# PSUM layout of the block-0 forward spectra, and the spectral products that read it

A Trainium2 kernel in raw Bass, reviewed for correctness before it was run.

## The reference

~~~python
import numpy as np
import jax
import jax.numpy as jnp
def _softmax(x, axis=-1):
    return jax.nn.softmax(x, axis=axis)
def _gelu(x):
    return jax.nn.gelu(x, approximate=True)
def _silu(x):
    return jax.nn.silu(x)
def _sigmoid(x):
    return jax.nn.sigmoid(x)
def _layernorm(x, axis=-1, eps=1e-05):
    m = jnp.mean(x, axis=axis, keepdims=True)
    v = jnp.var(x, axis=axis, keepdims=True)
    return (x - m) / jnp.sqrt(v + eps)
def _scatter_add(tgt, idx, src, axis=0):
    return tgt.at[idx].add(src)
def _segment_sum(src, seg, n):
    return jax.ops.segment_sum(src, seg, n)
kernel_name = 'mk_seq_preln_d1_jaxref_r8_d2c7a4'
def setup_inputs(seed: int=0):
    np.random.seed(seed)
    _w = jnp.asarray
    def _L0_attn_setup():
        import jax, jax.numpy as jnp
        import numpy as np
        key = jax.random.key(seed)
        kx, kt = jax.random.split(key)
        b, n, d = (4, 512, 128)
        x = jax.random.normal(kx, (b, n, d), dtype=jnp.float32)
        t = jax.random.normal(kt, (n, d), dtype=jnp.float32)
        return {'x': x, 't': t}
    _L0_attn_in = _L0_attn_setup()
    def _L0_ffn_setup():
        import jax, jax.numpy as jnp
        import numpy as np
        D = 128
        N_EXP = 8
        TOP_K = 1
        key = jax.random.key(seed)
        ks = jax.random.split(key, 7)
        s = 0.02
        return {'x': jax.random.normal(ks[0], (4, 256, D), jnp.float32), 'gate_w': jax.random.normal(ks[1], (D, N_EXP), jnp.float32) * s, 'gate_b': jnp.zeros((N_EXP,), jnp.float32), 'w1': jax.random.normal(ks[2], (N_EXP, D, 4 * D), jnp.float32) * s, 'b1': jnp.zeros((N_EXP, 4 * D), jnp.float32), 'w2': jax.random.normal(ks[3], (N_EXP, 4 * D, D), jnp.float32) * s, 'b2': jnp.zeros((N_EXP, D), jnp.float32)}
    _L0_ffn_in = _L0_ffn_setup()
    _d = {'L0_attn_x': _L0_attn_in['x'], 'L0_attn_t': _L0_attn_in['t'], 'L0_ffn_gate_w': _L0_ffn_in['gate_w'], 'L0_ffn_gate_b': _L0_ffn_in['gate_b'], 'L0_ffn_w1': _L0_ffn_in['w1'], 'L0_ffn_b1': _L0_ffn_in['b1'], 'L0_ffn_w2': _L0_ffn_in['w2'], 'L0_ffn_b2': _L0_ffn_in['b2']}
    _x0 = _d['L0_attn_x']
    _d['L0_attn_x'] = jax.random.normal(jax.random.fold_in(jax.random.key(seed), 1), (4, 512, 128), dtype=_x0.dtype)
    del _x0
    return _d
def reference(L0_attn_x, L0_attn_t, L0_ffn_gate_w, L0_ffn_gate_b, L0_ffn_w1, L0_ffn_b1, L0_ffn_w2, L0_ffn_b2):
    def _L0_attn_ref(x, t):
        import jax, jax.numpy as jnp
        import numpy as np
        b, n, d = x.shape
        L = 2 * n
        xf = jnp.fft.rfft(x.astype(jnp.float32), n=L, axis=1)
        tf = jnp.fft.rfft(t.astype(jnp.float32), n=L, axis=0)
        y = jnp.fft.irfft(xf * tf[None], n=L, axis=1)[:, :n, :]
        return y.astype(x.dtype)
    def _L0_ffn_ref(x, gate_w, gate_b, w1, b1, w2, b2):
        import jax, jax.numpy as jnp
        import numpy as np
        D = 128
        N_EXP = 8
        TOP_K = 1
        b, s, d = x.shape
        xf = x.reshape(-1, d)
        logits = xf @ gate_w + gate_b
        pb = jax.nn.softmax(logits, axis=-1)
        _, idx = jax.lax.top_k(pb, TOP_K)
        sel = jnp.any(idx[:, :, None] == jnp.arange(N_EXP)[None, None, :], axis=1)
        weights = pb * sel
        def expert_step(acc, params):
            w1e, b1e, w2e, b2e, wgt = params
            h = jax.nn.gelu(xf @ w1e + b1e, approximate=False)
            y = h @ w2e + b2e
            return (acc + wgt[:, None] * y, None)
        out0 = jnp.zeros_like(xf)
        out, _ = jax.lax.scan(expert_step, out0, (w1, b1, w2, b2, weights.T))
        return out.reshape(b, s, d)
    x = L0_attn_x
    x = x + _L0_attn_ref(_layernorm(x, axis=-1), L0_attn_t)
    x = x + _L0_ffn_ref(_layernorm(x, axis=-1), L0_ffn_gate_w, L0_ffn_gate_b, L0_ffn_w1, L0_ffn_b1, L0_ffn_w2, L0_ffn_b2)
    return x
_drawn_inputs = setup_inputs
def setup_inputs(seed=0):
    import zlib
    import numpy as np
    out = dict(_drawn_inputs(seed))
    spreads = {'L0_ffn_gate_b': (0.0, 0.8), 'L0_ffn_b1': (0.0, 0.8), 'L0_ffn_b2': (0.0, 2.0)}
    factors = {'L0_ffn_gate_w': 8.0, 'L0_ffn_w1': 8.0, 'L0_ffn_w2': 8.0}
    for name, (base, spread) in spreads.items():
        noise = np.random.default_rng([zlib.crc32(name.encode()), seed]).standard_normal(out[name].shape)
        drawn = base * np.exp(spread * noise) if base else spread * noise
        out[name] = jnp.asarray(drawn.astype(out[name].dtype))
    for name, factor in factors.items():
        out[name] = (out[name] * factor).astype(out[name].dtype)
    return out
~~~

## The kernel before

This version failed with a data race:

~~~text
PsumBankConflict: PSUM bank conflict (core 0): DVE READ(ps) and the earlier PE WRITE(ps) both use PSUM bank 0, partitions 0-31, and nothing orders them: the earlier instruction is PE instruction #26 and engine DVE is only synchronized with PE instructions through #20. Two engines may not access one 2048-byte PSUM bank within the same 32-partition quadrant at the same time, reads included and whether or not their bytes overlap (here partitions 0-127 on PE and 0-127 on DVE): the bank is one single-ported RAM per partition and the hardware does not arbitrate. On trn2 the NEFF runs to completion and NRT reports TRAINIUM_NC_ERROR_TYPE_PSUM_COLLISION (NRT_EXEC_COMPLETED_WITH_ERR, code 1004), a colliding read can return corrupted data and a colliding Activation or DVE write is mostly dropped; measured for every pairing of a PE write, an Activation read or write and a DVE read or write in one block, clean across quadrants and across banks. Order the two with a semaphore wait, or put them on different banks. (neuron-cc's scheduler fences such pairs, in a pass concourse does not run; Tile serializes the accesses to each PSUM bank.)
Prior Instruction I-2918 :  PE Matmult out=[dt.float32@ps_set+256:[[4096, 128], [1, 256]]] in=[dt.float32@xn_set+768:[[2048, 128], [1, 256]], dt.float32@fwd_sb_set+512:[[1024, 128], [1, 128]]] start_tensor_calc=False stop_tensor_calc=True tile_size=(128, 128) tile_position=(0, 0)  update:S[x_spec]++1
[cut]
~~~

~~~python
from contextlib import ExitStack
import concourse.bass as bass
from concourse import mybir
P = 128
ALU = mybir.AluOpType
ACT = mybir.ActivationFunctionType
F32 = mybir.dt.float32
I32 = mybir.dt.int32
U32 = mybir.dt.uint32
AX_X = mybir.AxisListType.X
B, N, D = 4, 512, 128
BLK = 2
S = N // BLK // P
KT = N // 2 // P
G = BLK * B * S
NE = 8
FF = 512
C = FF // P
TILES = G + NE - 1
EPS = 1e-5
ROW = D + 4
RSTD, NMR, WGT, TOK = D, D + 1, D + 2, D + 3
REGION = B * N + P
BLANK = NE * REGION
HG = G // BLK
NOB = 4
M_ID, M_RANK, M_ALT, M_PICK, M_CARRY = 0, P, 2 * P, 2 * P + 2, 2 * P + 2 + NE * HG
M_IOTA = M_CARRY + NE * HG
M_REG = M_IOTA + TILES * NE
M_COLS = M_REG + NE
def build(nc, x, taps, gate_w, gate_b, w1, b1, w2, b2, fwd, inv, misc, tok, out):
    with ExitStack() as ctx:
        def sb(name, shape, dt=F32):
            return ctx.enter_context(nc.sbuf_tensor(name, shape, dt))
        def sem(name):
            return ctx.enter_context(nc.semaphore(name))
        x_sb = sb("x_sb", [P, BLK, B, S, D])
        xn = sb("xn", [P, BLK, S, B, D])
        t_sb = sb("t_sb", [P, BLK, S, D])
        fwd_sb = sb("fwd_sb", [P, S, KT, 2, P])
        inv_sb = sb("inv_sb", [P, KT, 2, S, P])
        misc_sb = sb("misc_sb", [P, M_COLS])
        ones_sb = sb("ones_sb", [P, P])
        tok_sb = sb("tok_sb", [P, G], I32)
        gw_sb = sb("gw_sb", [P, NE])
        gb_sb = sb("gb_sb", [P, NE])
        w1_sb = sb("w1_sb", [P, NE, FF])
        w2_sb = sb("w2_sb", [P, NE, C, D])
        b1_sb = sb("b1_sb", [P, NE, C])
        b2_sb = sb("b2_sb", [P, NE, D])
        st = sb("st", [P, G, 6])
        mv = sb("mv", [P, G, 2])
        var = sb("var", [P, G])
        half = sb("half", [P, G])
        rstd = sb("rstd", [P, G])
        nmr = sb("nmr", [P, G])
        ts = sb("ts", [P, KT, BLK, 2, D])
        k0i = sb("k0i", [P, KT, 2, D])
        k1r = sb("k1r", [P, KT, D])
        k1i = sb("k1i", [P, KT, 2, D])
        pr = sb("pr", [P, KT, 3, 2, 2, N])
        ya = sb("ya", [P, KT, BLK, 2, N])
        rows = sb("rows", [P, G, ROW])
        xT = sb("xT", [P, G, P])
        df, ex, sc, oh, cum, pos = (sb(n, [P, NE, HG]) for n in ("df", "ex", "sc", "oh", "cum", "pos"))
        m8 = sb("m8", [P, 3, HG])
        first = sb("first", [P, BLK + 1, NE])
        cnt = sb("cnt", [P, NE])
        cnti = sb("cnti", [P, 2, NE], I32)
        ends = sb("ends", [P, 3, NE])
        freei = sb("freei", [P, NE], I32)
        slot = sb("slot", [P, G], U32)
        cmp = sb("cmp", [P, 3, TILES, NE])
        ecnt = sb("ecnt", [P, 2, TILES])
        eidx = sb("eidx", [P, TILES], I32)
        tfirst = sb("tfirst", [P, TILES], I32)
        blank = sb("blank", [P, ROW])
        xs = sb("xs", [P, TILES, ROW])
        xsn = sb("xsn", [P, 2, D])
        xsT = sb("xsT", [P, 2, P])
        wst = sb("wst", [P, 2, C, P])
        hT = sb("hT", [P, 2, C, P])
        yb = sb("yb", [P, 2, D])
        ob = sb("ob", [P, NOB, D])
        ib = sb("ib", [P, NOB, 1], U32)
        warm = sb("warm", [P, 2])
        ps = ctx.enter_context(nc.psum_tensor("ps", [P, 8, 512], F32))
        scratch = nc.dram_tensor("scratch", [BLANK + P, ROW], F32)
        x_in = [[sem(f"x_in{k}{h}") for h in range(2)] for k in range(BLK)]
        t_in, fwd_in, inv_in, misc_in, tok_in = (sem(n) for n in ("t_in", "fwd_in", "inv_in", "misc_in", "tok_in"))
        gate_in, w1_in, w2_in, b1_in, b2_in = (sem(n) for n in ("gate_in", "w1_in", "w2_in", "b1_in", "b2_in"))
        dve_step = sem("dve_step")
        pool_step = sem("pool_step")
        ones_set = sem("ones_set")
        half_set = sem("half_set")
        blank_set, blank_out = sem("blank_set"), sem("blank_out")
        free_row, region_set = sem("free_row"), sem("region_set")
        var_done, rstd_done, nmr_done = sem("var_done"), sem("rstd_done"), sem("nmr_done")
        xn_act, xn_dve = sem("xn_act"), sem("xn_dve")
        t_spec, t_copied, k0_done = sem("t_spec"), sem("t_copied"), sem("k0_done")
        x_spec, prods, y_spec, y_conv = sem("x_spec"), sem("prods"), sem("y_spec"), sem("y_conv")
        sums = sem("sums")
        tok_set = sem("tok_set")
        xt_psum, xt_done, logits = sem("xt_psum"), sem("xt_done"), sem("logits")
        df_done, ex_done, oh_done, cum_done, ranked = (sem(n) for n in ("df_done", "ex_done", "oh_done", "cum_done", "ranked"))
        free_done, blanks_out, tfirst_done = sem("free_done"), sem("blanks_out"), sem("tfirst_done")
        eidx_done, slot_done, rows_out = sem("eidx_done"), sem("slot_done"), sem("rows_out")
        xs_in = [sem(f"xs_in{n}") for n in range(TILES)]
        xsn_done, xsT_psum, xsT_done = sem("xsn_done"), sem("xsT_psum"), sem("xsT_done")
        wst_done, h_psum, h_done = sem("wst_done"), sem("h_psum"), sem("h_done")
        y_psum, yb_done, o_done = sem("y_psum"), sem("yb_done"), sem("o_done")
        o_out = [sem(f"o_out{n}") for n in range(NOB)]
        xng = xn.rearrange("p k s b d -> p (k s b) d")
        ident = misc_sb[:, M_ID:M_ID + P]
        rank_w = misc_sb[:, M_RANK:M_RANK + P]
        alt, nalt = misc_sb[:, M_ALT:M_ALT + 1], misc_sb[:, M_ALT + 1:M_ALT + 2]
        pick = misc_sb[:, M_PICK:M_PICK + NE * HG]
        carry = misc_sb[:, M_CARRY:M_CARRY + NE * HG]
        iota = misc_sb[0:1, M_IOTA:M_REG].rearrange("p (t e) -> p t e", e=NE)
        region = misc_sb[:, M_REG:M_COLS]
        lg_ps = ps[:, 0, 0:NE * HG]
        rank_ps = ps[:, 1, 0:NE * HG]
        tot_ps = ps[:, 1, NE * HG:NE * HG + NE]
        def x_group(g):
            k, s, b = g // HG, g // B % S, g % B
            return x_sb[:, k, b, s, :]
        def halves(a, k, h):
            return a.rearrange("p (k s h b) -> p k h s b", k=BLK, s=S, h=2)[:, k, h]
        def flat(a):
            return a.rearrange("p e g -> p (e g)")
        def by_group(a):
            return a.rearrange("p e g -> p g e")
        def all_e(a):
            return a.unsqueeze(1).to_broadcast([P, NE, HG])
        block = ctx.enter_context(nc.Block())
        @block.sync
        def _(sp):
            xv = x.rearrange("b (k p s) d -> k p b (s d)", k=BLK, s=S)
            def load_x(k, h):
                sp.dma_start(x_sb[:, k, 2 * h:2 * h + 2].rearrange("p b s d -> p b (s d)"),
                             xv[k, :, 2 * h:2 * h + 2, :]).then_inc(x_in[k][h], 16)
            load_x(0, 0)
            sp.dma_start(fwd_sb.rearrange("p a b c d -> p (a b c d)"), fwd).then_inc(fwd_in, 16)
            load_x(0, 1)
            load_x(1, 0)
            load_x(1, 1)
            sp.dma_start(inv_sb.rearrange("p a b c d -> p (a b c d)"), inv).then_inc(inv_in, 16)
            sp.dma_start(w1_sb[:], w1.rearrange("e d f -> d e f")).then_inc(w1_in, 16)
            sp.dma_start(w2_sb.rearrange("p e c d -> p e (c d)"),
                         w2.rearrange("e (p c) d -> p e (c d)", c=C)).then_inc(w2_in, 16)
            sp.wait_ge(blank_set, 2)
            sp.dma_start(scratch[BLANK:BLANK + P, :], blank[:]).then_inc(blanks_out, 16)
            sp.wait_ge(free_done, 1)
            for e in range(NE):
                r = sp.value_load(freei[0:1, e:e + 1], min_val=0, max_val=BLANK - P)
                sp.dma_start(scratch[bass.ds(r, P), :], blank[:]).then_inc(blanks_out, 16)
            sp.wait_ge(tfirst_done, 1)
            sp.wait_ge(blanks_out, 16 * (NE + 1))
            sp.wait_ge(rows_out, 16 * G)
            for t in range(TILES):
                r = sp.value_load(tfirst[0:1, t:t + 1], min_val=0, max_val=BLANK)
                sp.dma_start(xs[:, t, :], scratch[bass.ds(r, P), :]).then_inc(xs_in[t], 16)
        @block.scalar
        def _(act):
            act.dma_start(t_sb.rearrange("p k s d -> p k (s d)"),
                          taps.rearrange("(k p s) d -> p k (s d)", k=BLK, s=S)).then_inc(t_in, 16)
            act.dma_start(misc_sb[:], misc).then_inc(misc_in, 16)
            act.dma_start(tok_sb[:], tok).then_inc(tok_in, 16)
            act.dma_start(gw_sb[:], gate_w).then_inc(gate_in, 16)
            act.dma_start(gb_sb[0:1, :], gate_b.partition_broadcast(1)).then_inc(gate_in, 16)
            act.dma_start(b1_sb[:], b1.rearrange("e (p c) -> p e c", c=C)).then_inc(b1_in, 16)
            act.dma_start(b2_sb.rearrange("p e d -> p (e d)"),
                          b2.rearrange("e d -> (e d)").partition_broadcast(P)).then_inc(b2_in, 16)
            def normalize(src, g, scale, bias):
                nc.scalar.activation(xng[:, g, :], src, ACT.Identity, bias=bias, scale=scale).then_inc(xn_act, 1)
            for k in range(BLK):
                for h in range(2):
                    act.wait_ge(nmr_done, 2 * k + h + 1)
                    for g in range(k * HG + 2 * h, k * HG + 2 * h + 2):
                        normalize(x_group(g), g, rstd[:, g:g + 1], nmr[:, g:g + 1])
                    if k == 0 and h == 1:
                        for kt in range(KT):
                            act.wait_ge(t_spec, kt + 1)
                            nc.scalar.activation(ts[:, kt].rearrange("p k r d -> p (k r d)"), ps[:, 6 + kt, :],
                                                 ACT.Copy).then_inc(t_copied, 1)
            def gate_exp(k):
                act.wait_ge(df_done, k + 1)
                nc.scalar.activation(flat(ex), flat(df), ACT.Exp).then_inc(ex_done, 1)
            act.wait_ge(x_spec, 3 * BLK * KT)
            for c in range(BLK * S):
                if c == S:
                    gate_exp(0)
                act.wait_ge(nmr_done, 2 * BLK + c + 1)
                for g in range(B * c, B * c + 2):
                    normalize(rows[:, g, 0:D], g, rows[:, g, RSTD:RSTD + 1], rows[:, g, NMR:NMR + 1])
                act.wait_ge(xt_psum, c + 1)
                nc.scalar.activation(xT[:, B * c:B * c + B, :].rearrange("p g d -> p (g d)"),
                                     ps[:, 4 + c, :], ACT.Copy).then_inc(xt_done, 1)
            gate_exp(1)
            act.wait_ge(half_set, 1)
            nc.scalar.activation(warm[:, 0:1], half[:, 0:1], ACT.Gelu)
            act.wait_ge(b1_in, 16)
            act.wait_ge(eidx_done, 1)
            def step(t, par):
                e = act.value_load(eidx[0:1, t:t + 1], min_val=0, max_val=NE - 1)
                act.wait_ge(h_psum, t + 1)
                if t >= 2:
                    act.wait_ge(y_psum, t - 1)
                for c in range(C):
                    last = nc.scalar.activation(hT[:, par % 2, c, :], ps[:, 2 + par % 2, c * P:(c + 1) * P], ACT.Gelu,
                                                bias=b1_sb[:, bass.ds(e, 1), c])
                last.then_inc(h_done, 1)
            for t in range(TILES):
                step(t, t % 4)
        @block.gpsimd
        def _(pool):
            nc.gpsimd.memset(ones_sb[:], 1.0).then_inc(ones_set, 1)
            nc.gpsimd.memset(half[:], -0.5).then_inc(half_set, 1)
            nc.gpsimd.memset(blank[:, 0:TOK], 0.0).then_inc(blank_set, 1)
            nc.gpsimd.memset(blank.bitcast(I32)[:, TOK:TOK + 1], B * N).then_inc(blank_set, 1)
            pool.wait_ge(half_set, 1)
            for k in range(BLK):
                for h in range(2):
                    pool.wait_ge(var_done, 2 * k + h + 1)
                    nc.gpsimd.tensor_tensor(halves(rstd, k, h), halves(var, k, h), halves(half, k, h), ALU.pow
                                            ).then_inc(rstd_done, 1)
            for kt in range(KT):
                pool.wait_ge(t_copied, kt + 1)
                nc.gpsimd.tensor_scalar(k0i[:, kt, 0, :], ts[:, kt, 0, 1, :], -1.0, 1.0, ALU.mult, ALU.mult).then_inc(k0_done, 1)
                nc.gpsimd.tensor_scalar(k0i[:, kt, 1, :], ts[:, kt, 0, 1, :], 1.0, 1.0, ALU.mult, ALU.mult).then_inc(k0_done, 1)
            pool.wait_ge(tok_in, 16)
            nc.gpsimd.tensor_copy(rows.bitcast(I32)[:, :, TOK], tok_sb[:]).then_inc(tok_set, 1)
            for n, (kt, term) in enumerate(((0, 0), (1, 0), (0, 1), (1, 1))):
                pool.wait_ge(prods, n + 1)
                nc.gpsimd.tensor_tensor(ya[:, kt, term], pr[:, kt, term, 0], pr[:, kt, term, 1], ALU.add
                                        ).then_inc(y_spec if term == 0 else sums, 1)
            pool.wait_ge(prods, 5)
            nc.gpsimd.tensor_tensor(pr[:, 0, 2, 0], pr[:, 0, 2, 0], pr[:, 0, 2, 1], ALU.add).then_inc(sums, 1)
            def inv_sqrt(c):
                pool.wait_ge(var_done, 2 * BLK + c + 1)
                g0, g1 = B * c, B * c + B
                nc.gpsimd.tensor_tensor(rows[:, g0:g1, RSTD], var[:, g0:g1], half[:, g0:g1], ALU.pow).then_inc(rstd_done, 1)
            def scatter(g):
                nc.gpsimd.indirect_dma_start(
                    out=scratch.ap(), out_offset=bass.IndirectOffsetOnAxis(ap=slot[:, g:g + 1], axis=0),
                    in_=rows[:, g, :], in_offset=None).then_inc(rows_out, 16)
            pool.wait_ge(tok_set, 1)
            inv_sqrt(0)
            inv_sqrt(1)
            inv_sqrt(2)
            inv_sqrt(3)
            for g in range(G):
                if g % HG == 0:
                    pool.wait_ge(slot_done, g // HG + 1)
                scatter(g)
            for t in range(TILES):
                pool.wait_ge(o_done, t + 1)
                nc.gpsimd.indirect_dma_start(
                    out=out, out_offset=bass.IndirectOffsetOnAxis(ap=ib[:, t % NOB, :], axis=0),
                    in_=ob[:, t % NOB, :], in_offset=None, bounds_check=B * N - 1, oob_is_err=False
                ).then_inc(o_out[t % NOB], 16)
            for n in range(NOB):
                pool.wait_ge(o_out[n], 16 * len(range(n, TILES, NOB)))
        @block.vector
        def _(dve):
            done = [0]
            def link(ins):
                done[0] += 1
                ins.then_inc(dve_step, 1)
                dve.wait_ge(dve_step, done[0])
            def stats(groups, src, v, m):
                for g in groups:
                    last = nc.vector.bn_stats(st[:, g, :], src(g))
                link(last)
                for g in groups:
                    last = nc.vector.bn_aggr(mv[:, g, :], st[:, g, :])
                link(last)
                nc.vector.tensor_scalar(v, m, EPS, None, ALU.add).then_inc(var_done, 1)
            def normalize(g, src, scale, bias):
                nc.vector.tensor_scalar(xng[:, g, :], src, scale, bias, ALU.mult, ALU.add).then_inc(xn_dve, 1)
            means = mv[:, :, 0]
            def stats_x(k, h):
                dve.wait_ge(x_in[k][h], 16)
                stats([k * HG + s * B + 2 * h + b for s in range(S) for b in range(2)], x_group,
                      halves(var, k, h), halves(mv[:, :, 1], k, h))
            def normalize_x(k, h):
                n = 2 * k + h + 1
                dve.wait_ge(rstd_done, n)
                for s in range(S):
                    last = nc.vector.scalar_tensor_tensor(halves(nmr, k, h)[:, s], halves(means, k, h)[:, s], -1.0,
                                                          halves(rstd, k, h)[:, s], ALU.mult, ALU.mult)
                last.then_inc(nmr_done, 1)
                dve.wait_ge(nmr_done, n)
                for g in range(k * HG + B + 2 * h, k * HG + B + 2 * h + 2):
                    normalize(g, x_group(g), rstd[:, g:g + 1], nmr[:, g:g + 1])
            stats_x(0, 0)
            normalize_x(0, 0)
            stats_x(0, 1)
            stats_x(1, 0)
            normalize_x(0, 1)
            stats_x(1, 1)
            normalize_x(1, 0)
            normalize_x(1, 1)
            def k1_prep():
                dve.wait_ge(misc_in, 16)
                for kt in range(KT):
                    dve.wait_ge(t_copied, kt + 1)
                    nc.vector.scalar_tensor_tensor(k1r[:, kt, :], ts[:, kt, 0, 1, :], nalt, ts[:, kt, 1, 0, :], ALU.mult, ALU.add)
                    nc.vector.scalar_tensor_tensor(k1i[:, kt, 0, :], ts[:, kt, 0, 0, :], nalt, ts[:, kt, 1, 1, :],
                                                   ALU.mult, ALU.subtract)
                    link(nc.vector.scalar_tensor_tensor(k1i[:, kt, 1, :], ts[:, kt, 0, 0, :], alt, ts[:, kt, 1, 1, :],
                                                        ALU.mult, ALU.add))
            def times(kt, term, b0=0, b1=B):
                bank = 2 * kt + (4 if term == 2 else 0)
                spec = ps[:, bank:bank + 2, b0 * D:b1 * D].rearrange("p r (b d) -> p r b d", d=D)
                re = k1r[:, kt] if term == 1 else ts[:, kt, 0, 0, :]
                im = k1i[:, kt] if term == 1 else k0i[:, kt]
                to = pr[:, kt, term, :, :, b0 * D:b1 * D].rearrange("p n r (b d) -> p n r b d", d=D)
                nc.vector.tensor_tensor(to[:, 0], spec, re.unsqueeze(1).unsqueeze(1).to_broadcast([P, 2, b1 - b0, D]), ALU.mult)
                return nc.vector.tensor_tensor(to[:, 1], spec[:, ::-1], im.unsqueeze(2).to_broadcast([P, 2, b1 - b0, D]),
                                               ALU.mult)
            k1_prep()
            dve.wait_ge(k0_done, 2 * KT)
            for h in range(2):
                for kt in range(KT):
                    dve.wait_ge(x_spec, 4 * h + 2 * kt + 2)
                    last = times(kt, 0, 2 * h, 2 * h + 2)
                    if h:
                        last.then_inc(prods, 1)
            for kt in range(KT):
                times(kt, 1).then_inc(prods, 1)
            for kt in range(KT):
                dve.wait_ge(x_spec, 10 + 2 * kt)
                times(kt, 2).then_inc(prods, 1)
            dve.wait_ge(prods, 6)
            nc.vector.tensor_tensor(pr[:, 1, 2, 0], pr[:, 1, 2, 0], pr[:, 1, 2, 1], ALU.add).then_inc(sums, 1)
            dve.wait_ge(sums, 4)
            for kt in range(KT):
                nc.vector.tensor_tensor(ya[:, kt, 1], ya[:, kt, 1], pr[:, kt, 2, 0], ALU.add).then_inc(y_spec, 1)
            dve.wait_ge(gate_in, 32)
            nc.vector.tensor_copy(first[:, 0], region).then_inc(region_set, 1)
            dve.wait_ge(region_set, 1)
            def stats_x1(k, s):
                c = k * S + s
                g0 = B * c
                dve.wait_ge(y_conv, c + 1)
                link(nc.vector.tensor_tensor(rows[:, g0:g0 + B, 0:D], x_sb[:, k, :, s, :],
                                             ps[:, c, :].rearrange("p (b d) -> p b d", d=D), ALU.add))
                stats(range(g0, g0 + B), lambda g: rows[:, g, 0:D], var[:, g0:g0 + B], mv[:, g0:g0 + B, 1])
            def normalize_x1(k, s):
                c = k * S + s
                g0, n = B * c, 2 * BLK + c + 1
                dve.wait_ge(rstd_done, n)
                nc.vector.scalar_tensor_tensor(rows[:, g0:g0 + B, NMR], mv[:, g0:g0 + B, 0], -1.0, rows[:, g0:g0 + B, RSTD],
                                               ALU.mult, ALU.mult).then_inc(nmr_done, 1)
                dve.wait_ge(nmr_done, n)
                for g in range(g0 + 2, g0 + B):
                    normalize(g, rows[:, g, 0:D], rows[:, g, RSTD:RSTD + 1], rows[:, g, NMR:NMR + 1])
            def choose(k):
                lg_v = lg_ps.rearrange("p (e g) -> p e g", g=HG)
                dve.wait_ge(logits, k + 1)
                link(nc.vector.tensor_reduce(m8[:, 0], by_group(lg_v), AX_X, ALU.max))
                nc.vector.tensor_tensor(df[:], lg_v, all_e(m8[:, 0]), ALU.subtract).then_inc(df_done, 1)
                dve.wait_ge(df_done, k + 1)
                link(nc.vector.scalar_tensor_tensor(flat(sc), flat(df), 0.0, pick, ALU.is_ge, ALU.mult))
                link(nc.vector.tensor_reduce(m8[:, 1], by_group(sc), AX_X, ALU.max))
                nc.vector.tensor_tensor(oh[:], sc[:], all_e(m8[:, 1]), ALU.is_equal).then_inc(oh_done, 1)
                dve.wait_ge(oh_done, k + 1)
                nc.vector.tensor_tensor_scan(flat(cum), carry, flat(oh), 0.0, ALU.mult, ALU.add).then_inc(cum_done, 1)
            def place(k):
                h0, h1 = k * HG, (k + 1) * HG
                dve.wait_ge(ex_done, k + 1)
                link(nc.vector.tensor_reduce(m8[:, 2], by_group(ex), AX_X, ALU.add))
                nc.vector.reciprocal(rows[:, h0:h1, WGT], m8[:, 2])
                dve.wait_ge(ranked, k + 1)
                link(nc.vector.tensor_tensor(pos[:], rank_ps.rearrange("p (e g) -> p e g", g=HG), oh[:], ALU.mult))
                link(nc.vector.tensor_reduce(m8[:, 1], by_group(pos), AX_X, ALU.add))
                nc.vector.tensor_copy(slot[:, h0:h1], m8[:, 1]).then_inc(slot_done, 1)
                nc.vector.tensor_tensor(first[:, k + 1], first[:, k], tot_ps, ALU.add).then_inc(free_row, 1)
            stats_x1(0, 0)
            stats_x1(0, 1)
            normalize_x1(0, 0)
            normalize_x1(0, 1)
            stats_x1(1, 0)
            stats_x1(1, 1)
            choose(0)
            normalize_x1(1, 0)
            place(0)
            normalize_x1(1, 1)
            choose(1)
            place(1)
            dve.wait_ge(free_row, BLK)
            nc.vector.tensor_copy(freei[0:1, :], first[0:1, BLK]).then_inc(free_done, 1)
            link(nc.vector.tensor_tensor(cnt[0:1, :], first[0:1, BLK], region[0:1, :], ALU.subtract))
            link(nc.vector.tensor_scalar(cnti[0:1, 0], cnt[0:1, :], float(P - 1), None, ALU.add))
            link(nc.vector.tensor_scalar(cnti[0:1, 1], cnti[0:1, 0], 7, None, ALU.logical_shift_right))
            link(nc.vector.tensor_tensor_scan(ends[0:1, 0], ones_sb[0:1, 0:NE], cnti[0:1, 1], 0.0, ALU.mult, ALU.add))
            link(nc.vector.tensor_tensor(ends[0:1, 1], ends[0:1, 0], cnti[0:1, 1], ALU.subtract))
            def per_tile(a):
                return a.unsqueeze(1).to_broadcast([1, TILES, NE])
            nc.vector.tensor_tensor(cmp[0:1, 0], per_tile(ends[0:1, 0]), iota, ALU.is_le)
            nc.vector.tensor_tensor(cmp[0:1, 1], per_tile(ends[0:1, 1]), iota, ALU.is_le)
            link(nc.vector.tensor_tensor(cmp[0:1, 2], iota, per_tile(ends[0:1, 1]), ALU.subtract))
            nc.vector.tensor_reduce(ecnt[0:1, 0], cmp[0:1, 0], AX_X, ALU.add)
            nc.vector.tensor_tensor(cmp[0:1, 1], cmp[0:1, 1], cmp[0:1, 0], ALU.subtract)
            link(nc.vector.scalar_tensor_tensor(cmp[0:1, 2], cmp[0:1, 2], float(P), per_tile(region[0:1, :]),
                                                ALU.mult, ALU.add))
            link(nc.vector.scalar_tensor_tensor(cmp[0:1, 2], cmp[0:1, 2], float(-BLANK), cmp[0:1, 1], ALU.add, ALU.mult))
            nc.vector.tensor_scalar(eidx[0:1, :], ecnt[0:1, 0], float(NE - 1), None, ALU.min).then_inc(eidx_done, 1)
            link(nc.vector.tensor_reduce(ecnt[0:1, 1], cmp[0:1, 2], AX_X, ALU.add))
            nc.vector.tensor_scalar(tfirst[0:1, :], ecnt[0:1, 1], float(BLANK), None, ALU.add).then_inc(tfirst_done, 1)
            dve.wait_ge(eidx_done, 1)
            dve.wait_ge(w1_in, 16)
            dve.wait_ge(b2_in, 16)
            def finish(t, par):
                e = dve.value_load(eidx[0:1, t:t + 1], min_val=0, max_val=NE - 1)
                dve.wait_ge(y_psum, t + 1)
                nc.vector.tensor_tensor(yb[:, par % 2, :].unsqueeze(1), ps[:, 4 + par % 2, 0:D].unsqueeze(1),
                                        b2_sb[:, bass.ds(e, 1), :], ALU.add).then_inc(yb_done, 1)
                if t >= NOB:
                    dve.wait_ge(o_out[par], (t - par) * (16 // NOB))
                nc.vector.tensor_copy(ib[:, par, :], xs.bitcast(U32)[:, t, TOK:TOK + 1])
                dve.wait_ge(yb_done, t + 1)
                nc.vector.scalar_tensor_tensor(ob[:, par, :], yb[:, par % 2, :], xs[:, t, WGT:WGT + 1], xs[:, t, 0:D],
                                               ALU.mult, ALU.add).then_inc(o_done, 1)
            def step(t, par):
                if t >= 1:
                    finish(t - 1, (par - 1) % 4)
                if t + 3 < TILES:
                    u = t + 3
                    dve.wait_ge(xs_in[u], 16)
                    if u >= 2:
                        dve.wait_ge(xsT_psum, u - 1)
                    nc.vector.tensor_scalar(xsn[:, u % 2, :], xs[:, u, 0:D], xs[:, u, RSTD:RSTD + 1], xs[:, u, NMR:NMR + 1],
                                            ALU.mult, ALU.add).then_inc(xsn_done, 1)
                if 0 <= t + 2 < TILES:
                    u = t + 2
                    e = dve.value_load(eidx[0:1, u:u + 1], min_val=0, max_val=NE - 1)
                    if u >= 2:
                        dve.wait_ge(h_psum, u - 1)
                    nc.vector.tensor_copy(wst[:, par % 2], w1_sb[:, bass.ds(e, 1), :].rearrange("p e (q c) -> p (e c) q", c=C)
                                          ).then_inc(wst_done, 1)
                    dve.wait_ge(xsT_psum, u + 1)
                    nc.vector.tensor_copy(xsT[:, par % 2, :], ps[:, par % 2, 0:P]).then_inc(xsT_done, 1)
            for t in range(-3, TILES + 1):
                step(t, t % 4)
        @block.tensor
        def _(pe):
            def transform(dst, kt, ri, rhs):
                for s in range(S):
                    last = nc.tensor.matmul(dst, fwd_sb[:, s, kt, ri, :], rhs[s], start=(s == 0), stop=(s == S - 1))
                return last
            pe.wait_ge(fwd_in, 16)
            pe.wait_ge(t_in, 16)
            for kt in range(KT):
                for k in range(BLK):
                    for ri in range(2):
                        q = (2 * k + ri) * D
                        last = transform(ps[:, 6 + kt, q:q + D], kt, ri, [t_sb[:, k, s, :] for s in range(S)])
                last.then_inc(t_spec, 1)
            for k, b0, b1 in ((0, 0, 2), (0, 2, 4), (1, 0, 4)):
                pe.wait_ge(xn_act, k * B + b1)
                pe.wait_ge(xn_dve, k * B + b1)
                for kt in range(KT):
                    for ri in range(2):
                        bank = 4 * k + 2 * kt + ri
                        if bank >= 6:
                            pe.wait_ge(t_copied, bank - 5)
                        transform(ps[:, bank, b0 * D:b1 * D], kt, ri, [xn[:, k, s, b0:b1, :] for s in range(S)]
                                  ).then_inc(x_spec, 1)
            pe.wait_ge(inv_in, 16)
            pe.wait_ge(prods, 4)
            for k in range(BLK):
                pe.wait_ge(y_spec, 2 * k + 2)
                for s in range(S):
                    for kt in range(KT):
                        for ri in range(2):
                            last = nc.tensor.matmul(ps[:, S * k + s, :], inv_sb[:, kt, ri, s, :], ya[:, kt, k, ri, :],
                                                    start=(kt == 0 and ri == 0), stop=(kt == KT - 1 and ri == 1))
                    last.then_inc(y_conv, 1)
            pe.wait_ge(misc_in, 16)
            pe.wait_ge(gate_in, 32)
            pe.wait_ge(ones_set, 1)
            pe.wait_ge(prods, 6)
            lg_v = lg_ps.rearrange("p (e g) -> p g e", g=HG)
            for k in range(BLK):
                if k:
                    pe.wait_ge(slot_done, 1)
                nc.tensor.matmul(lg_v, ones_sb[0:1, :], gb_sb[0:1, :].unsqueeze(1).to_broadcast([1, HG, NE]),
                                 start=True, stop=False)
                for s in range(S):
                    c = k * S + s
                    pe.wait_ge(xn_act, HG + 2 * (c + 1))
                    pe.wait_ge(xn_dve, HG + 2 * (c + 1))
                    for b in range(B):
                        last = nc.tensor.transpose(ps[:, 4 + c, b * P:(b + 1) * P], xng[:, B * c + b, :], ident)
                    last.then_inc(xt_psum, 1)
                    pe.wait_ge(xt_done, c + 1)
                    for b in range(B):
                        last = nc.tensor.matmul(lg_v[:, s * B + b, :], xT[:, B * c + b, :], gw_sb[:], start=False,
                                                stop=(s == S - 1 and b == B - 1))
                last.then_inc(logits, 1)
                pe.wait_ge(free_row if k else region_set, 1)
                nc.tensor.matmul(rank_ps.rearrange("p (e g) -> p e g", g=HG), ones_sb[0:1, :],
                                 first[0:1, k].unsqueeze(2).to_broadcast([1, NE, HG]), start=True, stop=False)
                pe.wait_ge(oh_done, k + 1)
                nc.tensor.matmul(rank_ps, rank_w, flat(oh), start=False, stop=False)
                pe.wait_ge(cum_done, k + 1)
                nc.tensor.matmul(rank_ps, ones_sb[:], flat(cum), start=False, stop=True)
                nc.tensor.matmul(tot_ps, ones_sb[:], cum[:, :, HG - 1], start=True, stop=True).then_inc(ranked, 1)
            pe.wait_ge(w2_in, 16)
            pe.wait_ge(eidx_done, 1)
            pe.wait_ge(free_done, 1)
            def step(t, par):
                if t + 2 < TILES:
                    u = t + 2
                    pe.wait_ge(xsn_done, u + 1)
                    if u >= 2:
                        pe.wait_ge(xsT_done, u - 1)
                    nc.tensor.transpose(ps[:, par % 2, 0:P], xsn[:, par % 2, :], ident).then_inc(xsT_psum, 1)
                if 0 <= t + 1 < TILES:
                    u = t + 1
                    pe.wait_ge(xsT_done, u + 1)
                    pe.wait_ge(wst_done, u + 1)
                    if u >= 2:
                        pe.wait_ge(h_done, u - 1)
                    for c in range(C):
                        last = nc.tensor.matmul(ps[:, 3 - par % 2, c * P:(c + 1) * P], wst[:, 1 - par % 2, c, :],
                                                xsT[:, 1 - par % 2, :], start=True, stop=True)
                    last.then_inc(h_psum, 1)
                if t >= 0:
                    e = pe.value_load(eidx[0:1, t:t + 1], min_val=0, max_val=NE - 1)
                    pe.wait_ge(h_done, t + 1)
                    if t >= 2:
                        pe.wait_ge(yb_done, t - 1)
                    for c in range(C):
                        last = nc.tensor.matmul(ps[:, 4 + par % 2, 0:D], hT[:, par % 2, c, :], w2_sb[:, bass.ds(e, 1), c, :],
                                                start=(c == 0), stop=(c == C - 1))
                    last.then_inc(y_psum, 1)
            for t in range(-2, TILES):
                step(t, t % 4)
_INS = ['L0_attn_x', 'L0_attn_t', 'L0_ffn_gate_w', 'L0_ffn_gate_b', 'L0_ffn_w1', 'L0_ffn_b1', 'L0_ffn_w2', 'L0_ffn_b2']
def _constants(np):
    L = 2 * N // BLK
    k = np.arange(L // 2)
    n = np.arange(N // BLK)
    th = 2 * np.pi * np.outer(n, k + 0.5) / L
    f = np.stack([np.cos(th), -np.sin(th)], 1)
    fwd = f.reshape(P, S, 2, KT, P).transpose(0, 1, 3, 2, 4)
    inv = (f * (2.0 / L)).reshape(P, S, 2, KT, P).transpose(4, 3, 2, 1, 0)
    misc = np.zeros((P, M_COLS))
    misc[:, M_ID:M_ID + P] = np.eye(P)
    misc[:, M_RANK:M_RANK + P] = np.triu(np.ones((P, P)), 1) - 1
    misc[:, M_ALT] = 1 - 2 * (np.arange(P) % 2)
    misc[:, M_ALT + 1] = -misc[:, M_ALT]
    misc[:, M_PICK:M_CARRY] = np.repeat(np.arange(NE, 0, -1), HG)
    misc[:, M_CARRY:M_IOTA] = np.tile(np.arange(HG) > 0, NE)
    misc[:, M_IOTA:M_REG] = np.repeat(np.arange(TILES), NE)
    misc[:, M_REG:] = np.arange(NE) * REGION
    kk, ss, bb = np.meshgrid(np.arange(BLK), np.arange(S), np.arange(B), indexing="ij")
    tok = (bb * N + kk * (N // BLK) + ss).reshape(1, G) + S * np.arange(P)[:, None]
    return (fwd.reshape(P, -1).astype(np.float32), inv.reshape(P, -1).astype(np.float32),
            misc.astype(np.float32), tok.astype(np.int32))
def kernel(**inputs):
    import numpy as _np
    import concourse.bacc as _bacc
    from concourse import mybir as _mybir
    from concourse.bass_utils import run_bass_kernel_spmd as _run
    nc = _bacc.Bacc("TRN2", target_bir_lowering=False, num_devices=1)
    arrays, args = {}, []
    named = [(n, _np.ascontiguousarray(inputs[n])) for n in _INS]
    named += list(zip(("fwd", "inv", "misc", "tok"), map(_np.ascontiguousarray, _constants(_np))))
    for name, a in named:
        arrays[f"in_{name}_dram"] = a
        args.append(nc.dram_tensor(f"in_{name}_dram", a.shape, _mybir.dt.from_np(a.dtype), kind="ExternalInput").ap())
    out = nc.dram_tensor("out_0_dram", (B * N, D), _mybir.dt.float32, kind="ExternalOutput").ap()
    build(nc, *args, out)
    r = _run(nc, [arrays], core_ids=[0])
    return r.results[0]["out_0_dram"].reshape(B, N, D)
~~~

## The change

The previous version let the vector engine multiply the first two batches' spectra while TensorE was still writing the other two batches into the same PSUM banks. The change gives each batch half of block 0 its own pair of banks. One bank now holds the real and imaginary parts of a half for one `kt`, in columns 0–255 and 256–511. The vector products take their spectrum view from `b0 + kt`, the term-1 products are split into two halves, and block 1 keeps its four full banks 4–7.

~~~diff
--- before.py
+++ after.py
@@ -310,10 +310,13 @@
                                                    ALU.mult, ALU.subtract)
                     link(nc.vector.scalar_tensor_tensor(k1i[:, kt, 1, :], ts[:, kt, 0, 0, :], alt, ts[:, kt, 1, 1, :],
                                                         ALU.mult, ALU.add))
             def times(kt, term, b0=0, b1=B):
-                bank = 2 * kt + (4 if term == 2 else 0)
-                spec = ps[:, bank:bank + 2, b0 * D:b1 * D].rearrange("p r (b d) -> p r b d", d=D)
+                if term == 2:
+                    spec = ps[:, 4 + 2 * kt:6 + 2 * kt, :]
+                else:
+                    spec = ps[:, b0 + kt, :].rearrange("p (r n) -> p r n", r=2)
+                spec = spec.rearrange("p r (b d) -> p r b d", d=D)
                 re = k1r[:, kt] if term == 1 else ts[:, kt, 0, 0, :]
                 im = k1i[:, kt] if term == 1 else k0i[:, kt]
                 to = pr[:, kt, term, :, :, b0 * D:b1 * D].rearrange("p n r (b d) -> p n r b d", d=D)
                 nc.vector.tensor_tensor(to[:, 0], spec, re.unsqueeze(1).unsqueeze(1).to_broadcast([P, 2, b1 - b0, D]), ALU.mult)
@@ -327,9 +330,10 @@
                     last = times(kt, 0, 2 * h, 2 * h + 2)
                     if h:
                         last.then_inc(prods, 1)
             for kt in range(KT):
-                times(kt, 1).then_inc(prods, 1)
+                times(kt, 1, 0, 2)
+                times(kt, 1, 2, 4).then_inc(prods, 1)
             for kt in range(KT):
                 dve.wait_ge(x_spec, 10 + 2 * kt)
                 times(kt, 2).then_inc(prods, 1)
             dve.wait_ge(prods, 6)
@@ -462,12 +466,15 @@
                 pe.wait_ge(xn_act, k * B + b1)
                 pe.wait_ge(xn_dve, k * B + b1)
                 for kt in range(KT):
                     for ri in range(2):
-                        bank = 4 * k + 2 * kt + ri
-                        if bank >= 6:
-                            pe.wait_ge(t_copied, bank - 5)
-                        transform(ps[:, bank, b0 * D:b1 * D], kt, ri, [xn[:, k, s, b0:b1, :] for s in range(S)]
+                        if k:
+                            to = ps[:, 4 + 2 * kt + ri, :]
+                        else:
+                            to = ps[:, b0 + kt, ri * 2 * D:(ri + 1) * 2 * D]
+                        if k and kt:
+                            pe.wait_ge(t_copied, ri + 1)
+                        transform(to, kt, ri, [xn[:, k, s, b0:b1, :] for s in range(S)]
                                   ).then_inc(x_spec, 1)
             pe.wait_ge(inv_in, 16)
             pe.wait_ge(prods, 4)
             for k in range(BLK):
~~~

## The check

The check is the build for the chip, then a run in the instruction-level simulator with its race detector on. The run must end, and the outputs must be finite and agree with the reference within bounds. The ways it can end:

A. it passes
B. a data race: two accesses to the same memory (SBUF, PSUM or DRAM) that nothing orders, a PSUM bank conflict among them
C. a semaphore race: a wait that different increments can meet, or an increment or clear that is not ordered with a wait and can change what the wait sees
D. deadlock or hang: instructions wait on each other for ever, whether the build finds the cycle, the simulator stops, or the run times out
E. NaN or inf turns up in an output or on the way
F. wrong values: finite, but they differ from the reference by more than the check allows
G. a read of memory that was never written or still holds another tile's data, or an access out of bounds
H. the build refuses the kernel: no space, an operand or instruction that the hardware rules do not allow, or a check of the builder such as low-precision accumulation
I. the chip stops the program with an error

## The review, before the run

**Block-0 spectra, banks 0–3.** PE writes `ps[:, b0 + kt, ri * 2 * D:(ri + 1) * 2 * D]`. Half 0 fills banks 0 and 1, and half 1 fills banks 2 and 3. `x_spec` reaches 4 after half 0, 8 after half 1 and 12 after block 1.
- DVE waits for `4 * h + 2 * kt + 2`, which is 2, 4, 6, 8, and then reads banks 0, 1, 2, 3. Each bank is complete at its wait, and PE has moved on to other banks. The reported conflict is closed.
- The `ri=1` group's `start` clears written-bits over the bank, but the `ri=0` group is already finished and its data stay. The taps use the same pattern in banks 6 and 7.

**Block-1 spectra, banks 4–7.** `if k and kt: pe.wait_ge(t_copied, ri + 1)` guards banks 6 and 7 with 1 and 2, as before. Term 2 waits for 10 and 12 and reads 4:6 and 6:8. Safe.

**Views.** `spec` is [P,2,2,128] for halves and [P,2,4,128] for term 2. The broadcasts of `re` and `im` and the slice of `pr` have the same shapes. `spec[:, ::-1]` still swaps real and imaginary. Each product has one PSUM input. Safe.

**Counts.** `prods` gets 2 (term 0, `h=1`), 2 (term 1, second half only) and 2 (term 2), six in all. Pool's waits 1–5 and the waits for 4 and 6 still match. `y_spec` gets two from Pool, then two from DVE after `sums >= 4`, so no wait can be met by the wrong increments.

**Inverse transform into banks 0–3.** `pe.wait_ge(prods, 4)` covers every term-0 and term-1 read of these banks. DVE's `y_conv >= c + 1` covers the reads back. Safe.

**Bank 0 handed from the inverse transform to the logits: least trusted.** `lg_ps = ps[:, 0, 0:NE * HG]` lies in bank 0. The inverse result for c=0 is also in bank 0. DVE reads all of it in `stats_x1(0, 0)` through `ps[:, c, :]`.

The first logits write is the bias matmul `nc.tensor.matmul(lg_v, ones_sb[0:1, :], ...)`. At k=0 it is preceded only by `misc_in`, `gate_in`, `ones_set` and `prods >= 6`, plus the earlier `y_spec >= 4`.
- The first three are input DMAs and a memset.
- `prods` 6 comes from the term-2 product.
- `y_spec` 4 comes from DVE's `ya[:, kt, 1]` add.

Both DVE increments come before `stats_x1(0, 0)` in DVE's program, so neither proves that bank 0 has been read. The `xn_act`/`xn_dve >= HG + 2 * (c + 1)` waits would prove it, but they stand after the bias matmul. The `slot_done` wait applies only to k=1.

The eight inverse matmuls of block 1 probably give DVE time to read first, so values may survive. That is timing, not order. The Trainium skill's PSUM page requires accesses by two engines to one bank and quadrant to be ordered, whichever columns they touch. Here columns 0–63 overlap as well. The detector's message counts synchronised instructions, so an unordered read followed by a write is reported too. The previous run stopped at the spectra and never tested this point.

**Rest of the routing and expert phases.**
- The rank writes in bank 1 follow `xn_dve >= 12`, which comes after DVE's reads of banks 0 and 1.
- k=1 logits follow `slot_done`, and k=1 ranks follow `free_row`.
- Transposes into banks 4–7 follow `prods >= 6`.
- The expert loop's banks 0–5 alternate by parity with `xsT_done`, `h_done` and `yb_done`.
- `o_out` waits equal 16 per earlier use of the slot.

**Numerics and build.** The arithmetic is unchanged apart from placement. No new instruction form appears, and every spectrum is written before it is read.

Chances: A 0.09, B 0.83, C 0.02, D 0.01, E 0.01, F 0.02, G 0.01, H 0.01, I 0.00.

Forecast: B.

## The result

The version failed with a data race.

~~~text
PsumBankConflict: PSUM bank conflict (core 0): PE WRITE(ps) and the earlier DVE READ(ps) both use PSUM bank 0, partitions 0-31, and nothing orders them: the earlier instruction is DVE instruction #83 and engine PE is only synchronized with DVE instructions through #81. Two engines may not access one 2048-byte PSUM bank within the same 32-partition quadrant at the same time, reads included and whether or not their bytes overlap (here partitions 0-127 on DVE and 0-127 on PE): the bank is one single-ported RAM per partition and the hardware does not arbitrate. On trn2 the NEFF runs to completion and NRT reports TRAINIUM_NC_ERROR_TYPE_PSUM_COLLISION (NRT_EXEC_COMPLETED_WITH_ERR, code 1004), a colliding read can return corrupted data and a colliding Activation or DVE write is mostly dropped; measured for every pairing of a PE write, an Activation read or write and a DVE read or write in one block, clean across quadrants and across banks. Order the two with a semaphore wait, or put them on different banks. (neuron-cc's scheduler fences such pairs, in a pass concourse does not run; Tile serializes the accesses to each PSUM bank.)
Prior Instruction I-1758 : DVE TensorTensor wait:S[y_conv]>=1 out=[dt.float32@rows_set:[[2112, 128], [132, 4], [1, 128]]] in=[dt.float32@x_sb_set:[[2048, 128], [256, 4], [1, 128]], dt.float32@ps_set:[[4096, 128], [1, 512]]] op=AluOpType.add  update:S[dve_step]++1
Current Instruction I-2965 :  PE Matmult wait:S[prods]>=6 out=[dt.float32@ps_set:[[4096, 128], [1, 8], [8, 8]]] in=[dt.float32@gb_sb_set:[[8, 1], [0, 8], [1, 8]], dt.float32@ones_sb_set:[[128, 1], [1, 128]]] start_tensor_calc=True stop_tensor_calc=False tile_size=(32, 128) tile_position=(0, 0) 
~~~

## The repair

A later version passed the same check. Against the failing version:

~~~diff
--- before.py
+++ after.py
@@ -493,12 +493,13 @@
             for k in range(BLK):
                 if k:
                     pe.wait_ge(slot_done, 1)
-                nc.tensor.matmul(lg_v, ones_sb[0:1, :], gb_sb[0:1, :].unsqueeze(1).to_broadcast([1, HG, NE]),
-                                 start=True, stop=False)
                 for s in range(S):
                     c = k * S + s
                     pe.wait_ge(xn_act, HG + 2 * (c + 1))
                     pe.wait_ge(xn_dve, HG + 2 * (c + 1))
+                    if s == 0:
+                        nc.tensor.matmul(lg_v, ones_sb[0:1, :], gb_sb[0:1, :].unsqueeze(1).to_broadcast([1, HG, NE]),
+                                         start=True, stop=False)
                     for b in range(B):
                         last = nc.tensor.transpose(ps[:, 4 + c, b * P:(b + 1) * P], xng[:, B * c + b, :], ident)
                     last.then_inc(xt_psum, 1)
~~~

## Which parts matter

Each of these was run through the same check:

- only the part of the repair at lines 502 to 502 (from `for b in range(B):`) of the failing version: failed with a data race, as before

## Why

**The fault.** PSUM bank 0 serves two purposes in a row, and nothing orders the handover.

Its first use is the inverse transform. With `k = 0, s = 0`, the matmuls write `ps[:, S * k + s, :]`, which is bank 0, and then raise `y_conv` to 1. DVE reads the whole bank in `stats_x1(0, 0)`, in the add whose operand is `ps[:, c, :]`. This is the prior instruction in the message: it waits for `S[y_conv]>=1` and takes 512 PSUM columns per partition.

Its second use is the router logits: `lg_ps = ps[:, 0, 0:NE * HG]`, columns 0–63 of the same bank. The first PE write there is `nc.tensor.matmul(lg_v, ones_sb[0:1, :], ...)`. The message shows it with `wait:S[prods]>=6` and `start_tensor_calc=True`.

**Why PE's waits do not help.** At k=0, the waits before that matmul are `misc_in`, `gate_in`, `ones_set` and `prods` 6. Earlier in the PE program stands `y_spec` 4.
- The first three come from input DMAs and a memset on Pool.
- `prods` 6 is raised by the last term-2 product, and `y_spec` needs DVE's two `ya[:, kt, 1]` adds. All of these precede `stats_x1(0, 0)` in the DVE program.

The numbers in the message fit. Between the second `ya` add and the bank read, DVE issues only the copy to `first[:, 0]`. If waits are not counted, the read being #83 makes the copy #82 and the second `ya` add #81. PE is synchronised "through #81".

The fault lies in lines that the change did not touch. The earlier version has the same bias matmul and the same read, but its run stopped first at the spectra. The new bank layout removed that first report, and this one then appeared.

**The repair.** It moves the bias matmul below `pe.wait_ge(xn_act, HG + 2 * (c + 1))` and the matching `xn_dve` wait, under `if s == 0:`. With HG = 8, the wait at c=0 is for 10. The eight block normalisations in `normalize_x` bring `xn_dve` to 8. The next two increments come from `normalize_x1(0, 0)`, which DVE issues after `stats_x1(0, 0)` and `stats_x1(0, 1)`. The add that reads bank 0 is also wrapped in `link`, so DVE itself has waited for it to finish. PE's wait therefore proves that the bank has been read.

This cures the race and does not merely silence the check. The matmul still runs once per `k`, still carries `start=True`, and still precedes the gate matmuls that accumulate into the bank. The transposes that follow it write banks 4–7.

The removal at the old place is essential. The run with only the new lines inserted before `for b in range(B):` still had the early matmul and still raced. Removal without insertion is not run; by the code, the logits would then have neither their bias nor a starting matmul.

**Not settled.** The report proves a missing order. It does not show whether the two accesses overlapped in time or whether any value was wrong.

## On a chip

The fault could do harm on a chip: the Trainium skill's PSUM page says that a TensorE write and a VectorE read in one bank and quadrant at the same time raise a collision error (status 1004) and mostly return wrong data to the reader. By the code, a matmul that ran before the read would also replace columns 0–63 of the inverse result. No chip run is shown, so whether the timing would bring the two together is open.

## The review in hindsight

The review was right in letter, place and pair of instructions. The deciding step was to follow bank 0 past the changed lines to its next user and to ask of each PE wait which DVE instruction raises it: "Both DVE increments come before `stats_x1(0, 0)` in DVE's program, so neither proves that bank 0 has been read." It also observed that the `xn_act`/`xn_dve` waits "would prove it, but they stand after the bias matmul", which is the order that the repair sets right.

Its margin for DVE, "the eight inverse matmuls of block 1", also holds. In program order twelve inverse matmuls follow the one that raises `y_conv` to 1, but the first four, those of `k = 0, s = 1`, stand before PE's wait for `y_spec` 4. DVE's second `ya` add completes that count, and the bank read follows that add in DVE's program, so eight matmuls stand between PE's last ordering with DVE and the bias matmul. The review called this margin "timing, not order".

## What to carry to other kernels

When a PSUM bank is handed from one use to the next, find the last reader of the old contents on each engine, and check that a wait before the first new write is raised by that reader or by something ordered after its completion. A wait on the same engine's earlier work is not enough, however many instructions lie between. A fix for one reported race may let the run reach another one, so recheck the later uses of the same bank, the unchanged lines among them. When a wait that would give the order stands a few lines below the write, one repair is to move the write below it; a second copy there leaves the early write racing.
